# A change to a kernel

A Trainium2 kernel in Tile. Each change is traced through the code before it is run; then its result is given, and at the end why.

## The inputs

From the reference program:

~~~python
kernel_name = 'mk_metaformer_d2_conv_nchw128_0a6681'
~~~

The reference program's inputs, by name, type and shape:

~~~text
x: float32 [2, 128, 64, 64]
L0_conv_b1_offw: float32 [2, 128, 1, 1]
L0_conv_b1_offb: float32 [2]
L0_conv_b1_modw: float32 [1, 128, 1, 1]
L0_conv_b1_modb: float32 [1]
L0_conv_b1_regw: float32 [256, 128, 1, 1]
L0_conv_b1_gng: float32 [256]
L0_conv_b1_gnb: float32 [256]
L0_conv_b2_offw: float32 [2, 128, 1, 1]
L0_conv_b2_offb: float32 [2]
L0_conv_b2_modw: float32 [1, 128, 1, 1]
L0_conv_b2_modb: float32 [1]
L0_conv_b2_regw: float32 [256, 128, 1, 1]
L0_conv_b2_gng: float32 [256]
L0_conv_b2_gnb: float32 [256]
L0_conv_b3_offw: float32 [18, 128, 3, 3]
L0_conv_b3_offb: float32 [18]
L0_conv_b3_modw: float32 [9, 128, 3, 3]
L0_conv_b3_modb: float32 [9]
L0_conv_b3_regw: float32 [256, 128, 3, 3]
L0_conv_b3_gng: float32 [256]
L0_conv_b3_gnb: float32 [256]
L0_conv_b4_offw: float32 [98, 128, 7, 7]
L0_conv_b4_offb: float32 [98]
L0_conv_b4_modw: float32 [49, 128, 7, 7]
L0_conv_b4_modb: float32 [49]
L0_conv_b4_regw: float32 [256, 128, 7, 7]
L0_conv_b4_gng: float32 [256]
L0_conv_b4_gnb: float32 [256]
L0_conv_pool_w: float32 [256, 128, 1, 1]
L0_conv_pool_gng: float32 [256]
L0_conv_pool_gnb: float32 [256]
L0_conv_fuse_w: float32 [128, 1280, 1, 1]
L0_conv_fuse_gng: float32 [128]
L0_conv_fuse_gnb: float32 [128]
L0_ffn_router_w: float32 [128, 8]
L0_ffn_router_b: float32 [8]
L0_ffn_expert_w: float32 [8, 128, 128]
L0_ffn_expert_b: float32 [8, 128]
L1_conv_in_proj_w: float32 [512, 128]
L1_conv_dwconv_w: float32 [512, 1, 5, 5]
L1_conv_conv1d_w: float32 [256, 1, 4]
L1_conv_conv1d_b: float32 [256]
L1_conv_x_proj_w: float32 [40, 256]
L1_conv_dt_proj_w: float32 [256, 8]
L1_conv_dt_proj_b: float32 [256]
L1_conv_A_log: float32 [256, 16]
L1_conv_D: float32 [256]
L1_conv_out_proj_w: float32 [128, 256]
L1_conv_ca_fc1_w: float32 [16, 256]
L1_conv_ca_fc2_w: float32 [256, 16]
L1_conv_sa_conv_w: float32 [1, 2, 7]
L1_ffn_gate_w: float32 [64, 128]
L1_ffn_gate_b: float32 [64]
L1_ffn_weight1: float32 [64, 129, 512]
L1_ffn_weight2: float32 [64, 513, 128]
~~~

## The kernel

This version passes the check below. Parts that the changes do not touch are left out, as marked.

~~~python
# ... lines 1 to 6 stand in the diff
from concourse._compat import with_exitstack
F32 = mybir.dt.float32
I32 = mybir.dt.int32
AF = mybir.ActivationFunctionType
ALU = mybir.AluOpType
AX = mybir.AxisListType
PSUM = bass.MemoryType.PSUM
ET = mybir.EngineType
DRAM = bass.MemoryType.DRAM
P = 128
B = 2
C = 128
H = W = 64
N = H * W
NT = N // P
GT = 4
# ... lines 23 to 25 left out
NG = NT // GT
BRANCH = [(1, 0), (1, 0), (3, 1), (7, 3)]
TAPS = [(j, ky, kx, p) for j, (k, p) in enumerate(BRANCH) for ky in range(k) for kx in range(k)]
NTAP = len(TAPS)
# ... lines 30 to 32 left out
TW = H + 3
# ... lines 34 to 37 left out
LC = 512
# ... lines 39 to 44 left out
    (0.48989460429305826, -0.507486399893158, 0.7424575539234817),
    (0.5868072547341634, 0.09425357983670994, 0.991116262687965),
    (0.7107812553701236, 0.7469326608428299, 0.44209160016625004),
]
class Env:
    def __init__(self, tc, ctx, d):
        self.tc, self.nc, self.d = tc, tc.nc, d
        cp = ctx.enter_context(tc.tile_pool(name="const", bufs=1))
        nc = self.nc
# ... lines 54 to 62 stand in the diff
    nc.vector.tensor_scalar(out, var, eps, None, ALU.add)
    nc.scalar.activation(out, out, AF.Sqrt)
    yield
    yield
    nc.vector.reciprocal(out, out)
def token_norm_gen(env, pool, tag, src, dst, eps):
    nc = env.nc
    st = pool.tile([P, GT, 6], F32, name=tag + "_st", tag=tag + "_st")
    mv = pool.tile([P, GT, 2], F32, name=tag + "_mv", tag=tag + "_mv")
    rs = pool.tile([P, GT], F32, name=tag + "_rs", tag=tag + "_rs")
    for j in range(GT):
        nc.vector.bn_stats(st[:, j, :], src[:, j, :])
        nc.vector.bn_aggr(mv[:, j, :], st[:, j, :])
    yield from rstd_gen(nc, rs, mv[:, :, 1], eps)
    for j in range(GT):
        nc.vector.tensor_scalar(
            dst[:, j, :], src[:, j, :], mv[:, j, 0:1], rs[:, j : j + 1], ALU.subtract, ALU.mult
        )
    yield
def token_norm(*args):
    for _ in token_norm_gen(*args):
        pass
def transpose4(nc, ident, ps, srcs):
    for j, s in enumerate(srcs):
        nc.tensor.transpose(ps[:, j, :], s, ident)
def group_coefs_gen(env, pool, pp, mv, gamma, beta, gm, k, eps, tag):
    nc = env.nc
    new = lambda t: pool.tile([P, k], F32, name=f"{tag}_{t}", tag=f"{tag}_{t}")
# ... lines 91 to 94 left out
    for _ in range(4):
# ... lines 96 to 101 left out
    for _ in range(4):
        yield
    nc.vector.tensor_copy(v, ps[:, 1, :])
    yield from rstd_gen(nc, v, v, eps)
# ... lines 106 to 110 left out
class Side:
    def __init__(self):
        self.todo = deque()
    def add(self, *gens):
        self.todo.extend(gens)
    def step(self):
        while self.todo:
            try:
                next(self.todo[0])
                return
            except StopIteration:
                self.todo.popleft()
    def drain(self):
        while self.todo:
            self.step()
def mixed(gens, n):
    todo, live = deque(gens), deque()
    while todo or live:
        if todo and len(live) < n:
            live.append(todo.popleft())
        gen = live.popleft()
        try:
            next(gen)
            live.append(gen)
            yield
        except StopIteration:
            pass
def together(gens, n):
    for _ in mixed(gens, n):
        pass
class L0Conv:
    def __init__(self, env, ctx, x1):
        tc, nc, d = env.tc, env.nc, env.d
        self.env, self.x1 = env, x1
        pool = lambda name, bufs, **kw: ctx.enter_context(tc.tile_pool(name=name, bufs=bufs, **kw))
        wp = pool("l0w", 1)
        self.dp = pool("l0d", 1, space=DRAM)
        self.gn = wp.tile([P, 2, 10], F32, name="gn")
        self.gnf = wp.tile([P, 2], F32, name="gnf")
        self.stats = [wp.tile([P, 8, NG, 6], F32, name=f"stats{b}") for b in range(B)]
        self.xm = [wp.tile([P, 1], F32, name=f"xm{b}") for b in range(B)]
        self.table = [self.dp.tile([TW * TW, 4 * C], F32, name=f"table{b}", tag=f"table{b}") for b in range(B)]
        self.yd = [self.dp.tile([8, P, N], F32, name=f"yd{b}", tag=f"yd{b}") for b in range(B)]
        self.xp = [self.dp.tile([P, H + 6, W + 6], F32, name=f"xp{b}", tag=f"xp{b}") for b in range(B)]
        self.fd = [self.dp.tile([P, N], F32, name=f"fd{b}", tag=f"fd{b}") for b in range(B)]
        dram = lambda name, shape, dt: self.dp.tile(shape, dt, name=name, tag=name)
        self.w4d = {(1, g): dram(f"w4d{g}", [P, GT, NTAP, 4], F32) for g in range(NG)}
        self.idxd = {(1, g): dram(f"idxd{g}", [P, GT, NTAP], I32) for g in range(NG)}
        self.normed = set()
    def open_offsets(self, pool):
        wp = pool("l0a", 1)
        self.wcen = wp.tile([P, NO], F32, name="wcen")
        self.wring = wp.tile([P, 8, 174], F32, name="wring")
        self.wout = wp.tile([P, 40, 147], F32, name="wout")
        self.obias = wp.tile([P, NO], F32, name="obias")
        self.base = wp.tile([P, OT, 2 * NTAP], F32, name="base")
        self.ring = wp.tile([P, 7, RS + 1, W], F32, name="ring")
        self.padc = [wp.tile([P, 8, W + 6], F32, name=f"padc{i}") for i in range(2)]
        self.xsum = wp.tile([P, NG], F32, name="xsum")
        self.sp = pool("l0n", 1)
        self.op = pool("l0o", 1)
    def load_weights(self):
        nc, d = self.env.nc, self.env.d
        nc.scalar.dma_start(out=self.wcen, in_=d["wcen"])
        nc.scalar.dma_start(out=self.wring, in_=d["wring"])
        nc.scalar.dma_start(out=self.wout, in_=d["wout"])
        nc.scalar.dma_start(out=self.obias, in_=d["obias"].partition_broadcast(P))
# ... lines 178 to 218 stand in the diff
        at = self.padc[g % 2][:, :, 3 : 3 + W]
        nc.scalar.copy(at, pb.rearrange("p j (y x) -> p (j y) x", x=W))
        for dy in range(2):
            for dx in range(2):
                q = 2 * dy + dx
                to = tab[2 - dy : 2 - dy + H, 2 - dx : 2 - dx + W, q * C : (q + 1) * C]
                to = to.rearrange("(t two) x c -> two x t c", two=2)
                for yl in range(2):
                    nc.sync.dma_start(
# ... lines 228 to 235 stand in the diff
        nc = self.env.nc
        xm = self.xm[b]
        nc.vector.tensor_reduce(xm, self.xsum, AX.X, ALU.add)
# ... lines 239 to 250 stand in the diff
                    todo[0] = wait - 1, what
                else:
                    todo.popleft()
# ... lines 254 to 268 stand in the diff
            for k in range(GT):
                mats = self.products(2 * k)
                for i in range(7):
# ... lines 272 to 278 stand in the diff
                if k % OT == 0:
                    raw = self.op.tile([P, OT, NO], F32, name="raw")
                end = None
                if k % OT == OT - 1:
                    o = slice(k - OT + 1, k + 1)
                    store = (b, g, idx, w4) if dst is None and k == GT - 1 else None
                    end = functools.partial(
                        self.corners, g * GT + k - OT + 1, raw, idx[:, o, :], w4[:, o, :, :], store
                    )
# ... lines 288 to 296 stand in the diff
        self.env.nc.sync.dma_start(out=stage[:, :n, :], in_=self.xp[b][:, y0 : y0 + n, :])
        return stage
    def to_ring(self, stage, s, n):
        nc = self.env.nc
        for kx in range(7):
            nc.scalar.copy(self.ring[:, kx, s : s + n, :], stage[:, :n, kx : kx + W])
        if s == 0 and n == 2:
            nc.scalar.copy(self.ring[:, :, RS, :], self.ring[:, :, 0, :])
    def products(self, r0):
        nc = self.env.nc
        self.p_f.rotate(-1)
        po = self.po = self.p_f[0].tile([P, NO], F32, name="po")
# ... lines 309 to 311 left out
        mm = functools.partial
        todo = [mm(nc.tensor.matmul, po, win(3, 3), self.wcen, start=True, stop=False)]
        for i, (ky, kx) in enumerate(RING):
            todo.append(mm(nc.tensor.matmul, po[:, 6:], win(ky, kx), self.wring[:, i, :], start=False, stop=False))
        for i, (ky, kx) in enumerate(OUTER):
            last = i == len(OUTER) - 1
            todo.append(mm(nc.tensor.matmul, po[:, 33:], win(ky, kx), self.wout[:, i, :], start=False, stop=last))
        return todo
    def corners(self, t0, raw, idx, w4, store):
        nc, sp = self.env.nc, self.op
        yxm = sp.tile([P, 3, OT, NTAP], F32, name="yxm")
        for i, (k, _) in enumerate(BRANCH):
# ... lines 324 to 336 left out
        pos = yxm[:, 0:2, :, :].rearrange("p s j t -> p (s j t)")
        nc.vector.tensor_scalar(pos, pos, -2.0, H + 0.5, ALU.max, ALU.min)
# ... lines 339 to 343 left out
        nc.vector.tensor_copy(ii, pos)
        nc.vector.tensor_copy(fl, ii)
        yield
        nc.vector.tensor_tensor(up, fl, pos, ALU.is_gt)
        nc.vector.tensor_tensor(fl, fl, up, ALU.subtract)
        yield
        nc.vector.tensor_tensor(fr, pos, fl, ALU.subtract)
# ... lines 351 to 359 left out
        nc.vector.tensor_scalar(row, fl[:, 0:n], float(TW), float(2 * TW + 2), ALU.mult, ALU.add)
        nc.vector.tensor_tensor(idx.rearrange("p j t -> p (j t)"), row, fl[:, n:], ALU.add)
# ... lines 362 to 368 left out
        if store:
            b, g, idx, w4 = store
            nc.sync.dma_start(out=self.idxd[b, g], in_=idx)
            nc.sync.dma_start(out=self.w4d[b, g], in_=w4)
        yield
    def new_group(self, pool):
        w4 = pool.tile([P, GT, NTAP, 4], F32, name="w4")
        idx = pool.tile([P, GT, NTAP], I32, name="idx")
        return idx, w4
    def load_group(self, b, g):
        nc = self.env.nc
        idx, w4 = self.new_group(self.ip)
        nc.sync.dma_start(out=idx, in_=self.idxd[b, g])
        nc.sync.dma_start(out=w4, in_=self.w4d[b, g])
        return idx, w4
    def run(self, build, after):
        env, tc, nc = self.env, self.env.tc, self.env.nc
        pools = lambda ctx: lambda name, bufs, **kw: ctx.enter_context(tc.tile_pool(name=name, bufs=bufs, **kw))
        with ExitStack() as ctx:
            pool = pools(ctx)
            self.rp, self.regw = pool("l0rw", 1), {}
            self.ip = pool("l0i", 2)
            self.vp = pool("l0v", 6)
            self.stp = pool("l0s", 2)
            self.pending = []
            first = ctx.enter_context(ExitStack())
# ... lines 395 to 425 stand in the diff
            ahead = {}
            def runs():
                for g in range(1, NG):
                    ahead[g] = self.new_group(self.ip)
                    yield 0, g, ahead[g]
                    yield 1, g - 1, None
                yield 1, NG - 1, None
            conv.add(self.offset_stream(runs()))
            for g in range(NG):
                self.sample(0, g, *cur, conv, rest, 2 if g else 3)
                cur = ahead.get(g + 1)
            conv.drain()
            rest.drain()
            psum.close()
            first.close()
            side = ctx.enter_context(tc.tile_pool(name="l0ps", bufs=2, space=PSUM))
            rest.add(after(0, side))
            cur = self.load_group(1, 0)
            for g in range(NG):
                nxt = self.load_group(1, g + 1) if g + 1 < NG else None
                self.sample(1, g, *cur, conv, rest, 2)
                cur = nxt
            for f in self.late:
                f()
            for _, f in self.pending:
                f()
            self.pending = []
# ... lines 453 to 473 stand in the diff
                nc.vector.tensor_tensor(up, up, w, ALU.mult)
                for j in range(0, GT, 2):
                    two = slice(j, j + 2)
                    low = self.p_r.tile([P, 2, 2, C], F32, name="low")
                    w = pw[:, two, tw, 2:4].unsqueeze(3).to_broadcast([P, 2, 2, C])
                    nc.vector.tensor_tensor(low, v4[:, two, 2:4, :], w, ALU.mult)
                    nc.vector.tensor_tensor(up[:, two], up[:, two], low, ALU.add)
                pt = self.p_t.tile([P, GT, P], F32, name="pst")
# ... lines 482 to 493 left out
                self.late.append(functools.partial(self.product, b, g, br, t, st))
                if len(self.late) > 2:
                    self.late.popleft()()
                due = [f for n, f in self.pending if n == 0]
                self.pending = [(n - 1, f) for n, f in self.pending if n]
                for f in due:
                    f()
                conv.step()
                for _ in range(pace):
                    rest.step()
    def product(self, b, g, br, t, st):
# ... lines 505 to 507 left out
        if first:
            self.out = [self.p_o.tile([P, 512], F32, name="out") for _ in range(2)]
# ... lines 510 to 518 left out
        if t % CH == CH - 1 and c in (0, 1, 3, 4) and not (b == B - 1 and g == NG - 1 and c > 2):
            self.pending.append((4, functools.partial(self.load_chunk, c + 3 if c < 3 else c - 3)))
        if last:
            for half in range(2):
# ... lines 523 to 526 left out
                self.pending.append((4, functools.partial(nc.vector.bn_stats, self.stats[b][:, r, g, :], ys)))
    def finish(self, b, fp, sp, pp, cs):
        env, nc, d = self.env, self.env.nc, self.env.d
        x1, stats, xm = self.x1[b], self.stats[b], self.xm[b]
        ps = lambda shape, name: pp.tile(shape, F32, name=name, tag="m")
        fw = fp.tile([P, 10, C], F32, name="fw")
        pw = fp.tile([P, 256], F32, name="pwl")
        nc.sync.dma_start(out=fw, in_=d["fuse_w"])
        nc.sync.dma_start(out=pw, in_=d["pool_w"])
        mv = fp.tile([P, 10, 2], F32, name="mv")
        while self.made[b] < NG * NTAP or self.pending:
# ... lines 538 to 544 left out
        for half in range(2):
            nc.tensor.matmul(px[:, half : half + 1], pw[:, half * P : (half + 1) * P], xm, start=True, stop=True)
        nc.vector.tensor_copy(mv[:, 8:10, 0], px)
        yield
        coefs = group_coefs_gen(env, fp, pp, mv, self.gn[:, 0, :], self.gn[:, 1, :], env.gm16, 10, 1e-5, "ga")
        sc, sh = yield from coefs
# ... lines 551 to 561 left out
        nk = N // cs
# ... lines 563 to 570 left out
        for _ in range(3):
            yield
        held = deque()
        for g in range(nk):
            cut = slice(g * cs, (g + 1) * cs)
            yc = ycs.pop(g)
# ... lines 577 to 593 left out
        for _ in range(2):
# ... lines 595 to 601 left out
        def residual(g):
            cut = slice(g * 512, (g + 1) * 512)
            xc = sp.tile([P, 512], F32, name="xr", bufs=2)
# ... lines 605 to 615 left out
        yield from mixed([residual(g) for g in range(NG)], 2)
class L0Ffn:
    def __init__(self, env, dp, wp, gp):
        nc, d = env.nc, env.d
        self.env, self.dp, self.gp = env, dp, gp
# ... lines 621 to 630 left out
    def group(self, b, g, x1, x2, sp, pp):
        env, nc = self.env, self.env.nc
# ... lines 633 to 635 left out
        xc = sp.tile([P, GT, P], F32, name="xc")
# ... lines 637 to 642 left out
        for _ in range(2 + more):
            yield
        xn = sp.tile([P, GT, C], F32, name="xn")
        yield from token_norm_gen(env, sp, "n1", xt, xn, 1e-5)
        pb = bank([P, GT, P], "pb")
        transpose4(nc, env.ident, pb, [xn[:, j, :] for j in range(GT)])
# ... lines 649 to 654 left out
        for _ in range(2 + more):
# ... lines 656 to 658 left out
        nc.vector.tensor_tensor(lg, pl, self.rb.unsqueeze(1).to_broadcast([P, GT, E0]), ALU.add)
        s1 = sp.tile([P, GT], F32, name="s1")
        nc.vector.tensor_reduce(s1, lg, AX.X, ALU.max)
        nc.vector.tensor_tensor(lg, lg, s1.unsqueeze(2).to_broadcast([P, GT, E0]), ALU.subtract)
# ... lines 663 to 667 left out
        nc.vector.tensor_tensor(lg, lg, s1.unsqueeze(2).to_broadcast([P, GT, E0]), ALU.mult)
        mine = lg.unsqueeze(3).to_broadcast(big)
        other = lg.unsqueeze(2).to_broadcast(big)
# ... lines 671 to 675 left out
        nc.vector.tensor_tensor(eq, eq, self.tri.unsqueeze(1).to_broadcast(big), ALU.mult)
# ... lines 677 to 684 left out
        nc.vector.tensor_tensor(gate, gate, s1.unsqueeze(2).to_broadcast([P, GT, E0]), ALU.mult)
# ... lines 686 to 691 left out
        gd = self.dp.tile([E0, 512], F32, name=f"gd{b}_{g}", tag=f"gd{b}_{g}")
# ... lines 693 to 695 left out
        for _ in range(3 + 4 * more):
            yield
        flat = xnt.rearrange("p j t -> p (j t)").unsqueeze(1)
        h = E0 - self.gp
        if self.gp:
            nc.gpsimd.tensor_tensor(gb[:, h:, :], gb[:, h:, :], flat.to_broadcast([P, E0 - h, 512]), ALU.mult)
        for e in range(0, h, 2):
            nc.vector.tensor_tensor(
                gb[:, e : e + 2, :], gb[:, e : e + 2, :], flat.to_broadcast([P, 2, 512]), ALU.mult
            )
            yield
        po = bank([P, GT, C], "po")
        for j in range(GT):
            cut = slice(j * P, (j + 1) * P)
            for e in range(E0):
                nc.tensor.matmul(
                    po[:, j, :], gb[:, e, cut], self.ew[:, e * C : (e + 1) * C], start=e == 0, stop=False
# ... lines 713 to 716 left out
        for _ in range(1 + 2 * more):
# ... lines 718 to 721 left out
PH, PW = 8, 6
KP = (PH + 4) * (PW + 4)
NI, NJ = H // PH, (W + PW - 1) // PW
# ... lines 725 to 730 left out
def view(ap, offset, dims):
    return bass.AP(ap.tensor, ap.offset + offset, [list(ap.ap[0])] + [list(x) for x in dims])
def position_matrices(env, pos):
    nc, w = env.nc, env.d["dwconv_w"]
    n = KP * NPOS * CG
    flat = pos.rearrange("o p s c -> o p (s c)")
    for o in range(512 // CG):
        for at in range(0, NPOS * CG, 512):
            nc.sync.dma_start(out=flat[o, :, at : at + 512], in_=env.zero[:KP, :512])
            if at % 1024:
                yield
    for t in range(25):
        dy, dx = divmod(t, 5)
        for o in range(512 // CG):
            to = bass.AP(
                pos.tensor,
                pos.offset + o * n + (dy * (PW + 4) + dx) * NPOS * CG,
                [[((PW + 4) * NPOS + PW) * CG, PH], [(NPOS + 1) * CG, PW], [1, CG]],
            )
            src = w[t : t + 1, o * CG : (o + 1) * CG].unsqueeze(1).to_broadcast([1, PW, CG])
            nc.sync.dma_start(out=to, in_=src.to_broadcast([PH, PW, CG]))
            yield
class L1Conv:
    def __init__(self, env, dp, wp, x2, x3):
# ... lines 755 to 765 stand in the diff
        self.dtb = load("dt_proj_b", [P, 2])
        self.A = load("A_log", [P, 2, DS])
        self.D = load("D", [P, 2])
# ... lines 769 to 774 stand in the diff
        nc.scalar.activation(self.A, self.A, AF.Exp)
        nc.vector.tensor_scalar(self.A, self.A, -1.0, None, ALU.mult)
        self.xsd = [self.dp.tile([256, 3 + N], F32, name=f"xsd{b}", tag=f"xsd{b}") for b in range(B)]
        self.zsd = [self.dp.tile([256, N], F32, name=f"zsd{b}", tag=f"zsd{b}") for b in range(B)]
        self.att = [self.dp.tile([2, N + 6], F32, name=f"att{b}", tag=f"att{b}") for b in range(B)]
        self.sad = [self.dp.tile([1, N], F32, name=f"sad{b}", tag=f"sad{b}") for b in range(B)]
# ... lines 781 to 790 stand in the diff
        held = deque()
        def later(*todo):
            held.append(todo)
            if len(held) > 2:
                for f in held.popleft():
                    f()
        def last():
            while held:
# ... lines 799 to 802 left out
        copy = lambda out, in_: functools.partial(nc.scalar.copy, out, in_)
        ipw = sp.tile([P, 512], F32, name="ipw", bufs=1)
        nc.sync.dma_start(out=ipw, in_=d["in_proj_w"])
        hs = sp.tile([P, NJ, H + 4, PW + 4], F32, name="hs", bufs=1)
# ... lines 807 to 811 left out
        yield from mixed([self.norm(b, g, hs, sp, bank) for g in range(NG)], 2)
        yg = CG if b == 0 else 2 * CG
        zst = sp.tile([NPATCH, 2, 256 // yg, NPOS], F32, name="zst", bufs=1)
        for o in range(512 // CG):
# ... lines 816 to 819 left out
            nc.sync.dma_start(out=tm, in_=self.pos[o])
# ... lines 821 to 830 left out
            yield from last()
# ... lines 832 to 839 left out
            yield from last()
# ... lines 841 to 843 left out
            for py in range(PH):
                img = sp.tile([yg, NI, W], F32, name="img", tag="io", bufs=3)
                at = (o + 1) * CG % 256 or 256
                ch = slice(at - yg, at)
                dst = self.xsd[b][ch, 3:] if x_half else self.zsd[b][ch, :]
                dst = dst.rearrange("c (i y x) -> c y i x", y=PH, x=W)[:, py, :, :]
                for x0, nx in ((0, 4), (4, 2)):
# ... lines 851 to 853 left out
                    nj = NJ if x0 + nx <= W - PW * (NJ - 1) else NJ - 1
                    to = view(img, x0, [(W, NI), (PW, nj), (1, nx)])
                    todo = [copy(to, ps.rearrange("p x (i j) -> p i j x", j=NJ)[:, :, 0:nj, :])]
                    if x0:
                        todo.append(functools.partial(nc.sync.dma_start, out=dst, in_=img))
                    later(*todo)
                    if x0 or b == B - 1:
                        yield
            yield from last()
# ... lines 863 to 867 left out
            if o == 3:
                st = sp.tile([P, 2, 2, NG], F32, name="st8", bufs=1)
                yield from mixed([self.channel_stats(b, h, g, st, sp) for h in range(2) for g in range(NG)], 2)
                yield from self.channel_attention(b, st, sp, bank)
        yield from self.position_attention(b, zst, sp, bank)
    def norm(self, b, g, hs, sp, bank):
        env, nc = self.env, self.env.nc
        hn = sp.tile([P, GT, C], F32, name="hn", tag="io", bufs=3)
# ... lines 876 to 878 left out
        yield from token_norm_gen(env, sp, "n2", hn, hn, 1e-6)
# ... lines 880 to 883 left out
        pb = pb.rearrange("p j (y x) -> p (j y) x", x=W)
        rows = slice(2 + 8 * g, 10 + 8 * g)
        nc.scalar.copy(
            hs[:, 1:NJ, rows, 0:PW].rearrange("p j y x -> p y j x"),
            pb[:, :, 4:W].rearrange("p y (j x) -> p y j x", x=PW),
        )
        nc.scalar.copy(hs[:, 0, rows, 2:PW], pb[:, :, 0:4])
        nc.scalar.copy(hs[:, 0 : NJ - 1, rows, PW : PW + 4], hs[:, 1:NJ, rows, 0:4])
        yield
    def channel_stats(self, b, half, g, st, sp):
        nc = self.env.nc
        xs = sp.tile([P, 512], F32, name="xst", tag="io", bufs=3)
        nc.sync.dma_start(out=xs, in_=self.xsd[b][half * P : (half + 1) * P, 3 + g * 512 : 3 + (g + 1) * 512])
        for _ in range(3):
            yield
        nc.vector.tensor_reduce(st[:, half, 0, g : g + 1], xs, AX.X, ALU.add)
        nc.vector.tensor_reduce(st[:, half, 1, g : g + 1], xs, AX.X, ALU.max)
# ... lines 901 to 925 left out
    def position_attention(self, b, zst, sp, bank):
# ... lines 927 to 932 left out
        att = self.att[b]
# ... lines 934 to 944 left out
        yield from mixed([self.position_weights(b, g, sp, bank) for g in range(NG)], 3)
    def position_weights(self, b, g, sp, bank):
        nc, att = self.env.nc, self.att[b]
# ... lines 948 to 961 left out
    def prepare(self, b, k, sp, pp, res):
        env, nc = self.env, self.env.nc
# ... lines 964 to 966 left out
        xc = sp.tile([P, 2, LC + 3], F32, name="xc", bufs=1)
# ... lines 968 to 979 left out
        xs = sp.tile([P, 2, LC], F32, name="xs", bufs=1)
# ... lines 981 to 1036 left out
        for i, (sc, _, add) in enumerate(SQUARES):
# ... lines 1038 to 1052 left out
        res.update(xs=xs, zz=zz, dl=dl, du=du)
    def scan(self, sp, ps, pp, rest, ahead):
        env, nc = self.env, self.env.nc
# ... lines 1056 to 1066 left out
        for _ in gen:
# ... lines 1068 to 1088 left out
        adds, py = deque(), {}
        def add(k, half, by, what, first, last):
            if first:
                py[k, half] = ps.tile([P, LC], F32, name=f"py{half}", tag=f"py{half}", bufs=1)
            nc.tensor.matmul(py[k, half], by, what, start=first, stop=last)
# ... lines 1094 to 1100 left out
        side, keep = Side(), None
        for u, (k, n, half) in enumerate(units):
# ... lines 1103 to 1117 left out
            if last:
                side.drain()
# ... lines 1120 to 1138 left out
        for _ in project(B * NK - 1):
# ... lines 1140 to 1165 left out
    def run(self, after, ahead):
        tc = self.env.tc
        with (
            tc.tile_pool(name="scs", bufs=2) as sp,
            tc.tile_pool(name="scp", bufs=2, space=PSUM) as ps,
            tc.tile_pool(name="scm", bufs=3, space=PSUM) as pp,
        ):
            self.dtw = sp.tile([8, 256], F32, name="dtw", bufs=1)
            self.ow = sp.tile([P, 2, P], F32, name="ow", bufs=1)
            self.env.nc.sync.dma_start(out=self.dtw, in_=self.env.d["dt_proj_w"])
            self.env.nc.sync.dma_start(out=self.ow, in_=self.env.d["out_proj_w"])
            rest = Side()
            rest.add(after(pp))
            self.scan(sp, ps, pp, rest, ahead)
EC = 4
EQ = 16
NHC = HID // P
EARLY = 9
LATE = 4
class L1Ffn:
    def __init__(self, env, ctx):
        self.env, self.ctx = env, ctx
        self.early, self.w1 = None, []
# ... lines 1189 to 1192 left out
        self.env.nc.sync.dma_start(out=w1, in_=src)
        self.w1.append(w1)
    def ahead(self):
        if self.early is None:
            self.early = self.ctx.enter_context(self.env.tc.tile_pool(name="f1x", bufs=EARLY, side="right"))
        if len(self.w1) < EARLY:
            self.fetch(self.early)
    def run(self, x3, out):
        tc, nc, d = self.env.tc, self.env.nc, self.env.d
        env = self.env
        with ExitStack() as ctx:
            wp = ctx.enter_context(tc.tile_pool(name="f1w", bufs=1))
            late = ctx.enter_context(tc.tile_pool(name="f1y", bufs=LATE))
            G = wp.tile([P, N], F32, name="G")
            s1 = wp.tile([P, 1], F32, name="s1")
            w2b = wp.tile([P, C], F32, name="w2b")
            for b in range(B):
                nc.scalar.dma_start(out=w2b[b * E1 : (b + 1) * E1, :], in_=d["weight2"][:, HID, :])
            pq = ctx.enter_context(tc.tile_pool(name="f1q", bufs=1, space=PSUM))
            pd = [pq.tile([P, E1], F32, name=f"pd{b}") for b in range(B)]
            self.gate(x3, G, s1, pd, late)
            hp = ctx.enter_context(tc.tile_pool(name="f1h", bufs=1))
            ob = [hp.tile([P, P], F32, name=f"ob{b}") for b in range(B)]
            ip = ctx.enter_context(tc.tile_pool(name="f1i", bufs=6))
            x3t = {}
            work = [(b, g) for b in range(B) for g in range(NG)]
            def load(i):
                if i < len(work):
                    b, g = work[i]
                    x3t[i] = ip.tile([P, GT, C], F32, name="x3t")
                    nc.sync.dma_start(out=x3t[i], in_=x3[b][:, g * GT : (g + 1) * GT, :])
            self.experts(hp, pd, ob, w2b, late, lambda: [load(i) for i in range(5)])
            with (
                tc.tile_pool(name="f1o", bufs=3) as sp,
                tc.tile_pool(name="f1op", bufs=4, space=PSUM) as pp,
            ):
                for i, (b, g) in enumerate(work):
                    load(i + 5)
                    x = x3t.pop(i)
                    px = pp.tile([P, GT, P], F32, name="px")
                    flat = px.rearrange("p j t -> p (j t)")
                    nc.tensor.matmul(flat, ob[b], G[:, g * 512 : (g + 1) * 512], start=True, stop=False)
                    for j in range(GT):
                        nc.tensor.matmul(px[:, j, :], x[:, j, :], env.ident, start=False, stop=j == GT - 1)
                    so = sp.tile([P, 512], F32, name="so")
                    nc.vector.tensor_copy(so, flat)
                    nc.sync.dma_start(out=out[b, :, g * 512 : (g + 1) * 512], in_=so)
    def gate(self, x3, G, s1, pd, late):
        env, tc, nc, d = self.env, self.env.tc, self.env.nc, self.env.d
        with (
            tc.tile_pool(name="f1r", bufs=1) as rp,
            tc.tile_pool(name="f1s", bufs=2) as sp,
            tc.tile_pool(name="f1p", bufs=2, space=PSUM) as pp,
        ):
            xn = [rp.tile([P, NT, C], F32, name=f"xn{b}") for b in range(B)]
# ... lines 1248 to 1283 left out
            for g in range(NG):
# ... lines 1285 to 1290 left out
                for j in range(GT):
                    t = g * GT + j
                    for b in range(B):
                        nc.tensor.matmul(
                            pd[b], xn[b][:, t, :], gt[:, j, b * E1 : (b + 1) * E1], start=t == 0, stop=t == NT - 1
                        )
    def experts(self, hp, pd, ob, w2b, late, then):
        env, tc, nc, d = self.env, self.env.tc, self.env.nc, self.env.d
        K = E1 // EQ
        R = P // EQ
# ... lines 1301 to 1304 left out
        for q in range(K):
            nc.scalar.dma_start(
                out=w1b[:, q, :],
                in_=d["weight1"][q * EQ : (q + 1) * EQ, C, :].unsqueeze(1).to_broadcast([EQ, R, HID]),
# ... lines 1309 to 1311 left out
        for q in range(K):
            for c in range(NHC):
                to = view(pick, (q * NHC + c) * P + q * EQ, [(E1, B), (1, EQ)])
                nc.gpsimd.tensor_copy(to, view(env.ident, c * B, [(1, B), (R, EQ)]))
        for q in range(K):
            for b in range(B):
                to = view(own, q * EQ * P + b, [(P + R, EQ)])
                nc.vector.tensor_copy(to, pd[b][:, q * EQ : (q + 1) * EQ])
        with (
            tc.tile_pool(name="f1b", bufs=2) as bp,
            tc.tile_pool(name="f1hp", bufs=2, space=PSUM) as pp,
            tc.tile_pool(name="f1op1", bufs=1, space=PSUM) as po,
        ):
            w2 = {}
            def load(c):
                pool = self.early if c < EARLY else late
                w2[c] = pool.tile([P, EC, NHC, C], F32, name="wt")
                src = d["weight2"][c * EC : (c + 1) * EC, 0:HID, :].rearrange("e (p h) o -> p e h o", h=NHC)
                nc.sync.dma_start(out=w2[c], in_=src)
            for c in range(EARLY + LATE, E1 // EC):
                self.fetch(self.early if c % 2 else late)
            for q in range(K):
# ... lines 1334 to 1345 left out
                to = view(own, q * EQ * P, [(P + R, EQ), (B, NHC), (1, B)])
                nc.vector.tensor_copy(to, view(pt, 0, [(R, EQ), (P, NHC), (1, B)]))
# ... lines 1348 to 1351 left out
            for q in range(K):
                ph = pp.tile([P, NHC, C], F32, name="ph")
# ... lines 1354 to 1362 left out
                os = bp.tile([P, NHC, C], F32, name="os")
# ... lines 1364 to 1373 left out
def metaformer_kernel(ctx: ExitStack, tc: tile.TileContext, d: dict, out: bass.AP):
    env = Env(tc, ctx, d)
    dp = ctx.enter_context(tc.tile_pool(name="x", bufs=1, space=DRAM))
    tile_d = lambda shape, name: [dp.tile(shape, F32, name=f"{name}{b}", tag=f"{name}{b}") for b in range(B)]
    x1 = tile_d([P, N], "x1_")
    x2, x3 = tile_d([P, NT, C], "x2_"), tile_d([P, NT, C], "x3_")
    keep = ctx.enter_context(tc.tile_pool(name="keep", bufs=1))
    last = L1Ffn(env, ctx)
    with tc.manual_schedule(engines={ET.PE, ET.DVE, ET.Activation, ET.Pool, ET.SP}), ExitStack() as l0:
        mixer = L1Conv(env, dp, keep, x2, x3)
        def after(b, pp):
            first = b == 0
            with tc.tile_pool(name=f"fin{b}", bufs=1) as sp:
                yield from conv.finish(b, sp, sp, pp, 256)
            with tc.tile_pool(name=f"f0w{b}", bufs=1) as wp, tc.tile_pool(name=f"f0s{b}", bufs=2) as sp:
                ffn = L0Ffn(env, dp, wp, 0 if first else E0 // 2)
                yield from mixed([ffn.group(b, g, x1[b], x2[b], sp, pp) for g in range(NG)], 2)
# ... lines 1391 to 1397 stand in the diff
    import numpy as np
    a = {k: np.asarray(v) for k, v in i.items()}
    d = {"x": a["x"].reshape(B, C, N)}
    wmat, bias = [], []
    for j, (k, _) in enumerate(BRANCH):
        ow, ob = a[f"L0_conv_b{j + 1}_offw"], a[f"L0_conv_b{j + 1}_offb"]
        w = np.concatenate([ow[0::2], ow[1::2], a[f"L0_conv_b{j + 1}_modw"]], 0)
        wmat.append(w.transpose(1, 2, 3, 0))
# ... lines 1406 to 1411 left out
    d["regw"] = np.concatenate(
        [a[f"L0_conv_b{j + 1}_regw"].reshape(256, C, k * k).transpose(1, 2, 0) for j, (k, _) in enumerate(BRANCH)], 1
# ... lines 1414 to 1416 left out
    d["gn"] = np.stack(
        [np.concatenate([halves(a[f"L0_conv_{n}_{s}"]) for n in names], 1) for s in ("gng", "gnb")], 1
    )
    d["gnf"] = np.stack([a["L0_conv_fuse_gng"], a["L0_conv_fuse_gnb"]], 1)
    d["fuse_w"] = a["L0_conv_fuse_w"].reshape(C, 10, P).transpose(2, 1, 0)
    d["pool_w"] = a["L0_conv_pool_w"].reshape(256, C).T
    d["router_w"] = a["L0_ffn_router_w"]
    d["router_b"] = a["L0_ffn_router_b"]
    d["expert_w"] = a["L0_ffn_expert_w"].transpose(1, 0, 2).reshape(C, E0 * C)
    d["expert_b"] = a["L0_ffn_expert_b"].reshape(1, E0 * C)
    rows = lambda v: v.reshape(2, P, -1).transpose(1, 0, 2)
    d["in_proj_w"] = a["L1_conv_in_proj_w"].T
    d["dwconv_w"] = a["L1_conv_dwconv_w"].reshape(512, 25).T
    d["conv1d_w"] = rows(a["L1_conv_conv1d_w"])
    d["conv1d_b"] = halves(a["L1_conv_conv1d_b"])
    d["x_proj_w"] = rows(a["L1_conv_x_proj_w"].T)
    d["dt_proj_w"] = a["L1_conv_dt_proj_w"].T
    d["dt_proj_b"] = halves(a["L1_conv_dt_proj_b"])
    d["A_log"] = rows(a["L1_conv_A_log"])
    d["D"] = halves(a["L1_conv_D"])
    d["out_proj_w"] = rows(a["L1_conv_out_proj_w"].T)
    d["ca_fc1_w"] = rows(a["L1_conv_ca_fc1_w"].T)
# ... lines 1439 to 1447 left out
        same = part[:, None] // n == part[None, :] // n
        d[f"c_gm{n}"] = same.astype(np.float32) / n
    base = np.empty((P, OT, 2, NTAP), np.float32)
    for t, (_, ky, kx, pad) in enumerate(TAPS):
        base[:, :, 0, t] = 2 * np.arange(OT)[None, :] + (part // W)[:, None] + ky - pad
        base[:, :, 1, t] = (part % W)[:, None] + kx - pad
# ... lines 1454 to 1456 left out
def kernel(**inputs):
    import concourse.bacc as _bacc
    import concourse.tile as _tile
    from concourse import mybir as _mybir
    from concourse.bass_utils import run_bass_kernel_spmd as _run
# ... lines 1462 to 1467 left out
    out = nc.dram_tensor("out_dram", (B, C, N), F32, kind="ExternalOutput").ap()
# ... lines 1469 to 1471 left out
    return r.results[0]["out_dram"].reshape(B, C, H, W)
~~~

## The check

Each version is built for the chip and then run in the instruction-level simulator with its race detector on. The run must end, and the outputs must be finite and agree with the reference within bounds. A version can fail by a data race, a semaphore race, a deadlock, NaN or inf, wrong values, a read of memory that it has not written, or a refusal by the build. The simulator fills memory that was never written with NaN and refuses most reads of bytes that still belong to an earlier tile. Tile gives a tile its slot at its first write; tiles of one tag take their slots in the order in which the code first writes them, while other ready work may be reordered; a deadlock over slots is found when the kernel is built. The race detector takes semaphore waits and drains, with what follows from them, as order. Queue order serves between TensorE's matmuls and transposes, except in the row-tile case below; on another engine it does not order a compute instruction's write after an earlier compute instruction's read, whatever the distance. It also counts as data races, when nothing orders them, two engines on one PSUM bank and 32-partition quadrant, reads included; two matmuls from different row tiles of one tiling mode into one bank and quadrant; and two Pool instructions in which different Q7 cores both read or both write the same 16 partitions, the cores being counted from each operand's start partition. A wait on an engine's compute instruction covers its earlier compute instructions. Most reads of SBUF or PSUM bytes last written under another tensor's name are refused, padding included.

## Change 1, to the kernel above

~~~diff
--- before.py
+++ after.py
@@ -1,6 +1,7 @@
 import functools
 from collections import deque
 from contextlib import ExitStack
+from itertools import chain
 import concourse.bass as bass
 import concourse.tile as tile
 from concourse import mybir
@@ -54,9 +55,9 @@
         self.ident = cp.tile([P, P], F32, name="ident")
         nc.sync.dma_start(out=self.ident, in_=d["c_ident"])
         self.gm16 = cp.tile([P, P], F32, name="gm16")
-        nc.sync.dma_start(out=self.gm16, in_=d["c_gm16"])
+        nc.scalar.dma_start(out=self.gm16, in_=d["c_gm16"])
         self.gm8 = cp.tile([P, P], F32, name="gm8")
-        nc.sync.dma_start(out=self.gm8, in_=d["c_gm8"])
+        nc.scalar.dma_start(out=self.gm8, in_=d["c_gm8"])
         self.zero = cp.tile([P, 512], F32, name="zero")
         nc.vector.memset(self.zero, 0.0)
 def rstd_gen(nc, out, var, eps):
@@ -178,41 +179,43 @@
         nc.scalar.dma_start(out=self.base, in_=d["c_base"])
         nc.scalar.dma_start(out=self.gn, in_=d["gn"])
         nc.scalar.dma_start(out=self.gnf, in_=d["gnf"])
-        for c in range(3):
-            self.load_chunk(c)
-        self.load_chunk(5)
     def load_chunk(self, c):
         self.regw[c] = self.rp.tile([P, CH, 256], F32, name=f"regw{c % 3 if c < 5 else 5}")
         self.env.nc.sync.dma_start(out=self.regw[c], in_=self.env.d["regw"][:, c * CH : (c + 1) * CH, :])
     def zero_table(self, b):
         nc, z = self.env.nc, self.env.zero
-        t = self.table[b]
-        rows = t.rearrange("(y x) e -> y x e", x=TW)
-        for y in (0, 1, TW - 2, TW - 1):
-            nc.sync.dma_start(out=rows[y], in_=z[:TW, :512])
-        for x in (0, 1, TW - 2, TW - 1):
-            nc.sync.dma_start(out=rows[2 : TW - 2, x, :], in_=z[: TW - 4, :])
+        flat = self.table[b].rearrange("r e -> (r e)")
+        n = TW * 4 * C // P
+        for y in (0, TW - 2):
+            to = flat[y * P * n : (y + 2) * P * n].rearrange("(t p n) -> p t n", t=2, p=P)
+            nc.sync.dma_start(out=to, in_=z[:, :n].unsqueeze(1).to_broadcast([P, 2, n]))
+        yield
+        to = bass.AP(flat.tensor, flat.offset + (2 * TW - 2) * 4 * C, [[TW * 4 * C, H], [4 * C, 4], [1, 4 * C]])
+        nc.sync.dma_start(out=to, in_=z[:H, :].unsqueeze(1).to_broadcast([H, 4, 4 * C]))
+        yield
         for y in (0, 3 + H):
             nc.sync.dma_start(
                 out=self.xp[b][:, y : y + 3, :], in_=z[:, : 3 * (W + 6)].rearrange("p (y x) -> p y x", y=3)
             )
     def norm(self, b, pp, tag):
-        for g in range(NG):
-            yield from self.norm_group(b, g, self.sp, pp, tag)
+        yield from self.zero_table(b)
+        yield from mixed([self.norm_group(b, g, self.sp, pp, tag, slack=2) for g in range(NG)], 2)
         yield from self.norm_end(b)
-    def norm_group(self, b, g, sp, pp, tag):
+    def norm_group(self, b, g, sp, pp, tag, xc=None, slack=0):
         env, nc = self.env, self.env.nc
         tab = self.table[b].rearrange("(y x) e -> y x e", x=TW)
         xp = self.xp[b]
-        xc = sp.tile([P, 512], F32, name="xc")
-        nc.sync.dma_start(out=xc, in_=env.d["x"][b, :, g * 512 : (g + 1) * 512])
-        yield
+        if xc is None:
+            xc = sp.tile([P, 512], F32, name="xc")
+            nc.sync.dma_start(out=xc, in_=env.d["x"][b, :, g * 512 : (g + 1) * 512])
+            for _ in range(1 + slack):
+                yield
         pt = pp.tile([P, GT, P], F32, name="nrm_pt", tag=tag)
         transpose4(nc, env.ident, pt, [xc[:, j * P : (j + 1) * P] for j in range(GT)])
         xn = sp.tile([P, GT, C], F32, name="xn")
         nc.scalar.copy(xn, pt)
-        yield
-        yield
+        for _ in range(2 + slack):
+            yield
         yield from token_norm_gen(env, sp, "n0", xn, xn, 1e-6)
         pb = pp.tile([P, GT, P], F32, name="pad_pt", tag=tag)
         transpose4(nc, env.ident, pb, [xn[:, j, :] for j in range(GT)])
@@ -228,8 +231,8 @@
                         out=to[yl][:, g * GT : (g + 1) * GT, :], in_=xn[yl * W : (yl + 1) * W, :, :]
                     )
         nc.scalar.dma_start(out=xp[:, 3 + 8 * g : 11 + 8 * g, :], in_=self.padc[g % 2])
-        yield
-        yield
+        for _ in range(2 + slack):
+            yield
         nc.vector.tensor_reduce(self.xsum[:, g : g + 1], at, AX.XY, ALU.add)
         yield
     def norm_end(self, b):
@@ -239,12 +242,12 @@
         nc.vector.tensor_scalar(xm, xm, 1.0 / N, None, ALU.mult)
         self.normed.add(b)
         yield
-    def offset_stream(self, runs):
+    def offset_stream(self, runs, ahead=None):
         nc = self.env.nc
-        chain = iter(())
+        arith = iter(())
         todo = deque()
         def piece():
-            nonlocal chain
+            nonlocal arith
             if todo:
                 wait, what = todo[0]
                 if wait:
@@ -254,15 +257,16 @@
                     k, po, raw, end = what
                     nc.vector.tensor_tensor(raw[:, k % OT, :], po, self.obias, ALU.add)
                     if end:
-                        yield from chain
-                        chain = end()
-            next(chain, None)
+                        yield from arith
+                        arith = end()
+            next(arith, None)
             yield
         for b, g, dst in runs:
-            assert b in self.normed
+            while not (ahead or b in self.normed):
+                yield from piece()
             idx, w4 = dst or self.new_group(self.op)
             yb = 8 * g
-            stage = self.rows(b, yb, 8)
+            stage = ahead or self.rows(b, yb, 8)
             yield from piece()
             self.to_ring(stage, 0, 8)
             yield from piece()
@@ -272,7 +276,7 @@
                     for m in mats[7 * i : 7 * i + 7]:
                         m()
                     if k + 1 < GT and i == 1:
-                        stage = self.rows(b, yb + 2 * k + 8, 2)
+                        stage = ahead[:, 2 * k + 8 :] if ahead else self.rows(b, yb + 2 * k + 8, 2)
                     if k + 1 < GT and i == 4:
                         self.to_ring(stage, (2 * k + 8) % RS, 2)
                     yield from piece()
@@ -288,9 +292,10 @@
                 todo.append((5 if len(self.p_f) > 1 else 0, (k, self.po, raw, end)))
                 if len(self.p_f) == 1:
                     yield from piece()
+            ahead = None
         while todo:
             yield from piece()
-        for _ in chain:
+        for _ in arith:
             yield
     def rows(self, b, y0, n):
         stage = self.sp.tile([P, 8, W + 6], F32, name="stage", bufs=1)
@@ -395,31 +400,52 @@
             self.open_offsets(pools(first))
             for i in range(2):
                 nc.vector.memset(self.padc[i], 0.0)
-            self.zero_table(0)
+            psum = ctx.enter_context(ExitStack())
+            right = lambda name: pools(psum)(name, 1, space=PSUM, side="right")
+            self.p_f = deque([right("l0po")])
+            cur = self.new_group(self.ip)
             with (
                 tc.tile_pool(name="nrm", bufs=3) as sp,
                 tc.tile_pool(name="nrmp", bufs=4, space=PSUM) as pp,
             ):
-                together([self.norm_group(0, g, sp, pp, "nrm") for g in range(NG)], 3)
-            self.load_weights()
-            self.zero_table(1)
-            for _ in self.norm_end(0):
-                pass
+                xs = []
+                for g in range(NG):
+                    if g % GT == 0:
+                        x = self.vp.tile([P, GT, 4 * C], F32, name="v")
+                    xs.append(x[:, g % GT, :])
+                    nc.sync.dma_start(out=xs[g], in_=env.d["x"][0, :, g * 512 : (g + 1) * 512])
+                self.load_weights()
+                for _ in self.zero_table(0):
+                    pass
+                norms = [self.norm_group(0, g, sp, pp, "nrm", x) for g, x in enumerate(xs)]
+                together(norms[:2], 2)
+                stage = sp.tile([P, 14, W + 6], F32, name="stage0", bufs=1)
+                nc.sync.dma_start(out=stage, in_=self.xp[0][:, 0:14, :])
+                others = Side()
+                others.add(mixed(norms[2:], 3))
+                for _ in range(24):
+                    others.step()
+                offsets = self.offset_stream([(0, 0, cur)], stage)
+                while others.todo:
+                    next(offsets)
+                    for _ in range(3):
+                        others.step()
+                self.load_chunk(0)
+                for _ in self.norm_end(0):
+                    pass
+                for _ in offsets:
+                    pass
             self.p_w = pool("l0pw", 1, space=PSUM)
             self.p_r = pool("l0pr", 1, space=PSUM)
             self.p_t = pool("l0pt", 2, space=PSUM)
             self.p_o = pool("l0py", 2, space=PSUM)
-            psum = ctx.enter_context(ExitStack())
-            self.p_f = deque([pools(psum)("l0po", 1, space=PSUM)])
+            self.pending = [(n, functools.partial(self.load_chunk, c)) for n, c in ((1, 1), (10, 2), (30, 5))]
             early = psum.enter_context(ExitStack())
-            p_m = pools(early)("l0pm", 1, space=PSUM)
+            p_m = pools(early)("l0pm", 1, space=PSUM, side="right")
             def more():
                 early.close()
-                self.p_f.append(pools(psum)("l0po2", 1, space=PSUM))
+                self.p_f.append(right("l0po2"))
                 yield
-            cur = self.new_group(self.ip)
-            for _ in self.offset_stream([(0, 0, cur)]):
-                pass
             conv, rest = Side(), Side()
             self.late, self.made = deque(), [0, 0]
             rest.add(self.norm(1, p_m, "misc"), more(), build)
@@ -453,21 +479,31 @@
             rest.drain()
     def sample(self, b, g, idx, w4, conv, rest, pace):
         env, nc = self.env, self.env.nc
-        pw = None
+        pw, vs = None, {}
+        def gather(v, t, tiles):
+            for j in tiles:
+                nc.gpsimd.indirect_dma_start(
+                    out=v[:, j, :],
+                    out_offset=None,
+                    in_=self.table[b],
+                    in_offset=bass.IndirectOffsetOnAxis(ap=idx[:, j, t : t + 1], axis=0),
+                )
         for br, (k, _) in enumerate(BRANCH):
             for t in range(FIRST[br], FIRST[br] + k * k):
                 tw = t % HT
                 if tw == 0:
                     pw = self.p_w.tile([P, GT, HT, 4], F32, name="pw")
                     nc.vector.tensor_copy(pw, w4[:, :, t : t + HT, :])
-                v = self.vp.tile([P, GT, 4 * C], F32, name="v")
-                for j in range(GT):
-                    nc.gpsimd.indirect_dma_start(
-                        out=v[:, j, :],
-                        out_offset=None,
-                        in_=self.table[b],
-                        in_offset=bass.IndirectOffsetOnAxis(ap=idx[:, j, t : t + 1], axis=0),
-                    )
+                if b == 0 and g == 0 and t == 0:
+                    for i in range(6):
+                        vs[i] = self.vp.tile([P, GT, 4 * C], F32, name="v")
+                        gather(vs[i], i, range(0, 2))
+                if t in vs:
+                    v = vs.pop(t)
+                    gather(v, t, range(2, GT))
+                else:
+                    v = self.vp.tile([P, GT, 4 * C], F32, name="v")
+                    gather(v, t, range(GT))
                 v4 = v.rearrange("p j (q c) -> p j q c", q=4)
                 up = v4[:, :, 0:2, :]
                 w = pw[:, :, tw, 0:2].unsqueeze(3).to_broadcast([P, GT, 2, C])
@@ -755,11 +791,13 @@
         nc, d = env.nc, env.d
         self.env, self.dp, self.x2, self.x3 = env, dp, x2, x3
         self.pos = dp.tile([512 // CG, KP, NPOS, CG], F32, name="pos")
+        self.wp = wp
+    def constants(self):
+        nc, d, wp = self.env.nc, self.env.d, self.wp
         def load(name, shape, src=None):
             t = wp.tile(shape, F32, name="w_" + name)
             nc.sync.dma_start(out=t, in_=d[name] if src is None else src)
             return t
-        self.wp = wp
         self.c1w = load("conv1d_w", [P, 2, 4])
         self.c1b = load("conv1d_b", [P, 2])
         self.xpw = load("x_proj_w", [P, 2, 40])
@@ -769,6 +807,7 @@
         self.fc1 = load("ca_fc1_w", [P, 2, 16])
         self.fc2 = load("ca_fc2_w", [16, 256])
         self.saw = load("sa_conv_w", [14, 1])
+        yield
         self.sqb = wp.tile([P, len(SQUARES)], F32, name="sqb")
         for i, (_, t, _) in enumerate(SQUARES):
             nc.vector.memset(self.sqb[:, i : i + 1], t)
@@ -781,10 +820,11 @@
         self.w1 = [wp.tile([P, 2, 4], F32, name=f"w1_{b}") for b in range(B)]
         for b in range(B):
             for h in range(2):
-                nc.sync.dma_start(out=self.xsd[b][h * P : (h + 1) * P, 0:3], in_=env.zero[:, 0:3])
+                nc.sync.dma_start(out=self.xsd[b][h * P : (h + 1) * P, 0:3], in_=self.env.zero[:, 0:3])
             for s in range(2):
-                nc.sync.dma_start(out=self.att[b][s : s + 1, 0:3], in_=env.zero[0:1, 0:3])
-                nc.sync.dma_start(out=self.att[b][s : s + 1, N + 3 :], in_=env.zero[0:1, 0:3])
+                nc.sync.dma_start(out=self.att[b][s : s + 1, 0:3], in_=self.env.zero[0:1, 0:3])
+                nc.sync.dma_start(out=self.att[b][s : s + 1, N + 3 :], in_=self.env.zero[0:1, 0:3])
+            yield
     def convs(self, b, sp, pp):
         env, nc, d = self.env, self.env.nc, self.env.d
         bank = lambda shape, name: pp.tile(shape, F32, name=name, tag="m")
@@ -1391,7 +1431,7 @@
             with tc.tile_pool(name=f"cv{b}", bufs=2) as sp:
                 yield from mixer.convs(b, sp, pp)
         conv = L0Conv(env, l0, x1)
-        conv.run(position_matrices(env, mixer.pos), after)
+        conv.run(chain(mixer.constants(), position_matrices(env, mixer.pos)), after)
         mixer.run(functools.partial(after, 1), last.ahead)
     last.run(x3, out)
 def _layout(i):
~~~

### Trace

1. The diff, hunk by hunk.
- Imports: `chain` is added.
- `Env`: `gm16` and `gm8` loads move from sync to scalar.
- `load_weights`: the four chunk loads leave it.
- `zero_table`: `table{b}` is zeroed by three DMAs, with yields.
- `norm`: zeroes its own table, then runs `norm_group` through `mixed(..., 2)` with `slack=2`, in `self.sp`.
- `norm_group`: optional `xc` and longer pauses.
- `offset_stream`: `chain` becomes `arith`; an `ahead` stage is accepted.
- `run`: `l0po`, `l0pm`, `l0po2` go to the right side of PSUM; x groups are staged in `vp` tiles; `stage0` is added; chunks 1, 2, 5 go to `pending`.
- `sample`: six tiles `v` are partly gathered in advance.
- `L1Conv`: constants move into a generator `constants()`, chained before `position_matrices`.

2. Does the new zeroing cover the same border? TW = 67, n = 67*512/128 = 268, and P*n = 34304 is one table row. `y` = 0 covers rows 0 and 1, and `y` = 65 covers 65 and 66. The side DMA starts at entry 2*67-2 = 132, that is (1,65), and takes (1,65), (1,66), (2,0), (2,1); trip 63 ends at (65,1). Rows 2 to 64 get x = 0, 1, 65, 66, as before. The overlaps with the full rows write zero over zero, and the group writes follow in program order, so Tile's dependency tracking orders them. The source `z[:, :268]` lies inside 512 columns. Coverage is complete.

3. Do the PSUM banks fit? In the first phase `nrmp` has 4 and `l0po` 1. Later `l0pw` 1, `l0pr` 1, `l0pt` 2, `l0py` 2 make 6 on the left, and `l0po` and `l0pm` make 2 on the right: 8 of the 8 banks that the Trainium skill's PSUM page gives. `more()` closes `l0pm`, the last pool opened on the right, before opening `l0po2`. The count closes at 8.

4. Are weight chunks there in time? `self.pending` starts with waits 1, 10, 30, counted once per tap, so chunks load at taps 1, 10 and 30 of the first group. `late` keeps two products, so the product of tap t is emitted at tap t+2. With chunks of 10 taps (60 taps, six chunks), chunk 1 is read from tap 12, chunk 2 from 22 and chunk 5 from 52. Each load is emitted before its reader. Chunk 0 is loaded before `sample`. This closes.

5. Batch 1's normalisation: do two live groups fit in the slots? The pool is `self.sp = self.pool`-style code, literally `self.sp = pool("l0n", 1)`, which the diff leaves alone. The tiles `xc` and `xn` have no `bufs=` of their own, so each tag has one slot. The PSUM pool is `p_m = pools(early)("l0pm", 1, space=PSUM, side="right")`, and both `pt` and `pb` carry `tag=tag`, here "misc": again one slot.

6. The segments of one `norm_group` with `slack=2`, between yields:
- s1: DMA into `xc`; three yields.
- s4: `transpose4` into `pt`, then `nc.scalar.copy(xn, pt)`; four yields.
- s8: `bn_stats`, `bn_aggr`, add and `Sqrt`; two yields.
- s10: reciprocal and the normalising `tensor_scalar` into `xn`; one yield.
- s11: `transpose4` into `pb` from `xn`, copy to `padc`, DMAs from `xn` into the table; four yields.
- s15: `tensor_reduce` on `at`.

7. The order that `mixed(gens, 2)` emits: the first trip runs g0 s1. The second appends g1 behind g0 and runs g0 s2. Then come g1 s1, g0 s3, g1 s2, g0 s4, g1 s3, g0 s5, g1 s4, g0 s6, g1 s5, g0 s7, g1 s6, g0 s8, and so on. So g1 s4 is emitted just after g0 s5, and g0 s11 only after g1 s8.

8. Tag `xc`: g1 s1 needs the slot that g0 holds until its s4 transposes. Those depend only on the DMA of g0, which is issued already. This wait alone can end; it merely stalls the SP queue.

9. Tag `xn`: g0 writes its tile in s4 and reads it last in s11 (transposes into `pb` and the table DMAs). g1 first writes its `xn` in s4, with one slot, so `nc.scalar.copy(xn, pt)` of g1 must wait for g0 s11.

10. Can g0 s11 happen? Its `pb` is the third tile of tag "misc": first writes come in code order as `pt` of g0 (s4), `pt` of g1 (s4), `pb` of g0 (s11). With one bank, `pb` of g0 waits for the release of `pt` of g1. That release needs its only reader, `nc.scalar.copy(xn, pt)` of g1, which step 9 makes wait for the transposes into `pb` of g0. The circle is closed: copy g1, then `xn` of g0, then `pb` of g0, then `pt` of g1, then copy g1.

11. A second circle passes through the engine queue. `tc.manual_schedule(engines={... ET.Activation ...})` keeps the written order on ScalarE. The copy of g1 stands ahead of g0's `Sqrt` in s8, and g0's s10 and s11 need that square root. In that written order the `Sqrt` cannot pass the blocked copy.

12. Could the batch-0 path have the same trouble? It uses `nrm` with 3 buffers, `nrmp` with 4 banks, and `mixed(norms[2:], 3)` or `together(norms[:2], 2)`. Three `xn` slots serve three live groups. At most one PSUM tile per live group is held, and four banks serve them. That path has no such circle.

13. Does the batch-1 generator surely run? `rest.add(self.norm(1, p_m, "misc"), more(), build)` is stepped by `rest.step()` in `sample(0, ...)` and drained by `rest.drain()`. Each step advances `mixed` by one trip, so interleaving with other work does not change the order of steps 7 and 10.

14. Remaining places. The early gathers make six `v` tiles in a pool of 6; the first four taps that finish free slots in code order, and x's two `v` tiles are last read by batch-0 transposes already emitted. `constants()` writes its tiles before `position_matrices` and before `convs`, since `rest` runs in order. `stage0` holds rows 0 to 13, reached by `ahead[:, 2 * k + 8 :]` with two rows, up to row 13 at k = 2. None yields an earlier failure.

15. Forecast: the slot cycle in `norm(1, ...)`, from one `xn` slot and one "misc" bank with two groups alive, follows from tag order alone on every schedule. It should be reported as a deadlock when the kernel is built, before any value is computed.

Verdict before the run: it deadlocks (chance of passing: 3 in 100).

### Result

The version deadlocked.

~~~text
DeadlockException: Deadlock detected!
Tile xn_1045 (needed by I-1046, InstTensorCopy from kernel.py::216) is waiting for a slot of tag 'xn' (without tag= or offset=, a tile's tag is its name) of pool 'l0n' (bufs=1); all of that tag's slots are held by xn_995.
Tile v_1438 (needed by I-1441, InstDMACopy from kernel.py::485) is waiting for a slot of tag 'v' (without tag= or offset=, a tile's tag is its name) of pool 'l0v' (bufs=6); all of that tag's slots are held by v_1128, v_1195, v_1257, v_1312, v_1348, v_1394.
Tile pst_1148 (needed by I-1149, InstMatmult from kernel.py::520) is waiting for a slot of tag 'pst' (without tag= or offset=, a tile's tag is its name) of pool 'l0pt' (bufs=2); all of that tag's slots are held by pst_1060, pst_1095.
If the tiles on a line above must be live at the same time, raise bufs= for their tag or give some of them another tag.
  line 1509, in kernel: with _tile.TileContext(nc) as tc:
~~~

## Trying a fix

Step 9 found this: `xn_1045` waits in pool `l0n` (bufs=1) for `xn_995`; the `v` and `pst` lines follow. A repair must give two live groups two `xn` slots, and two of `mv` and `rs`, since g1's s8 precedes g0's s10. One "misc" bank then suffices.

~~~diff
--- before.py
+++ after.py
@@ -169,5 +169,5 @@
         self.padc = [wp.tile([P, 8, W + 6], F32, name=f"padc{i}") for i in range(2)]
         self.xsum = wp.tile([P, NG], F32, name="xsum")
-        self.sp = pool("l0n", 1)
+        self.sp = pool("l0n", 2)
         self.op = pool("l0o", 1)
     def load_weights(self):
@@ -207,5 +207,5 @@
         xp = self.xp[b]
         if xc is None:
-            xc = sp.tile([P, 512], F32, name="xc")
+            xc = sp.tile([P, 512], F32, name="xc", bufs=1)
             nc.sync.dma_start(out=xc, in_=env.d["x"][b, :, g * 512 : (g + 1) * 512])
             for _ in range(1 + slack):
~~~

With two slots, g1's copy into `xn` no longer waits for g0's s11, and each bank tile is read right after it is written. The `xc` tile keeps one slot, whose wait ends at the s4 transposes. The extra `l0n` space, 2208 bytes per partition, about equals what the `nrm` pool lost by staging x elsewhere, net of `stage0`. Remaining risks are SBUF space and a second fault among the early gathers that the deadlock hid. Chance of passing: 77 in 100.

The patched version passed the check.

The run confirms that two slots for `xn`, `mv` and `rs`, with one "misc" bank, end the deadlock for the check; the patched version was not run on a chip. The patch cures the fault and keeps both groups alive. It costs SBUF, and with one `xc` slot group 1's load still waits for group 0's transposes. Whether `mv` and `rs` need two slots was not tested alone.

## Why change 1 failed

The rule is that a tag at bufs=1 has one slot, and the next tile's first write waits for the last use of the tile before it. Here the tag is `xn` of pool `l0n`: group 1's copy in s4 waits for group 0's s11. Such a wait blocks for good when the last use itself depends on the write that waits, here through work queued behind that write on an engine of fixed order, as in step 11, and through the slot of another tag, as in step 10; step 11 takes ScalarE's fixed order from `tc.manual_schedule`. Before the change, `norm` ran each group to its end before starting the next, so one slot served.

On a chip. The build stops while the instructions are being ordered, so no program exists and nothing reaches a chip.

The trace in hindsight. The forecast was right. Steps 9 and 11 decided it, and both hold.

Step 10's circle also holds, but the "misc" bank is not itself the fault: the patched version keeps it at one buffer, since group 1's copy into its own `xn` frees it. Beyond the circles of steps 10 and 11, the trace missed a third, over the single `mv` and `rs` slots on VectorE, which the patched version also removes.

Step 4's ten taps per chunk rests on `CH`, whose line is left out. The passing run supports steps 2, 3, 4, 12 and 14 as far as the check reaches.

To carry over. When a loop that ran one generator at a time becomes `mixed(..., 2)` over a bufs=1 pool, list for each tag the first write and last read of both live groups, the small statistics tiles included, and see whether the second group's write is queued ahead of work that must free the first group's tile, or holds that work up through the slot of another tag.
